# A change to a kernel

A Trainium2 kernel in raw Bass. Each change is traced through the code before it is run; then its result is given, and at the end why.

## The inputs

From the reference program:

~~~python
kernel_name = 'mk_flamingo_gated_d2_seqx_r8_60c9e1'
~~~

The reference program's inputs, by name, type and shape:

~~~text
x: float32 [8, 128, 512]
ctx_4096: float32 [8, 128, 512]
mask_SxS2_bk0: bool [128, 128]
g_xattn: float32 [2]
g_ffn: float32 [2]
L0_xattn_Wq: float32 [512, 4096]
L0_xattn_Wk: float32 [512, 512]
L0_xattn_Wv: float32 [512, 512]
L0_xattn_Wo: float32 [4096, 512]
L0_ffn_gate_w: float32 [512, 8]
L0_ffn_up_w: float32 [512, 1024]
L0_ffn_down_w: float32 [1024, 512]
L0_ffn_fc1_w: float32 [512, 256]
L0_ffn_fc2_w: float32 [256, 512]
L0_ffn_expert_w: float32 [256, 256]
L0_ffn_ln_gamma: float32 [512]
L0_ffn_ln_beta: float32 [512]
L1_xattn_w_q: float32 [512, 512]
L1_xattn_w_k: float32 [128, 512]
L1_xattn_w_v: float32 [128, 512]
L1_xattn_w_out: float32 [512, 512]
L1_ffn_gate_w: float32 [8, 512]
L1_ffn_gate_b: float32 [8]
L1_ffn_expert_w: float32 [8, 512, 512]
L1_ffn_expert_b: float32 [8, 512]
~~~

## The kernel

This version passes the check below. Parts that the changes do not touch are left out, as marked.

~~~python
from contextlib import ExitStack
import concourse.bass as bass
from concourse import mybir
ALU = mybir.AluOpType
ACT = mybir.ActivationFunctionType
F32 = mybir.dt.float32
F32R = mybir.dt.float32r
U8 = mybir.dt.uint8
U32 = mybir.dt.uint32
I32 = mybir.dt.int32
AX_X = mybir.AxisListType.X
AX_XY = mybir.AxisListType.XY
P = 128
B = 8
D = 512
KT = D // P
HALF = 4
# ... lines 18 to 22 left out
STEPS = NQUAD * B
# ... lines 24 to 28 left out
M1 = 4
SLOTS1 = H1 // G1
QUADS1 = 2 * B
SCALE1 = float(D1) ** -0.5
MASKED = -3.0e38
NE = 8
TILES = B + NE - 1
CHOICE = 6
INT = 1024
LAT = 256
IT = INT // P
LT = LAT // P
def program(nc, x, ctxT, mask, g_xattn, g_ffn, Wq, Wk, Wv, Wo, gate0, up_w, down_w, fc1_w, fc2_w,
            latent_w, ln_gamma, ln_beta, wqT, wkT, wvT, woutT, gate1T, gate1_b, expertT, expert_b, out):
    ctx = ExitStack()
    with ctx:
        def sb(name, shape, dt=F32):
            return ctx.enter_context(nc.sbuf_tensor(name, shape, dt))
        def sem(name):
            return ctx.enter_context(nc.semaphore(name))
        PS = ctx.enter_context(nc.psum_tensor("PS", [P, 8, 512], F32))
        bank = [PS[:, k, :] for k in range(8)]
        X = sb("X", [P, B, D])
# ... lines 52 to 57 left out
        raw = sb("raw", [P, 4, 512])
        hrow = sb("hrow", [P, 2, 512])
        V1w = sb("V1w", [P, B * G1 * (D1 + 1) + 32 - (D1 + 1)])
        V1 = V1w[:, 0:B * G1 * (D1 + 1)].rearrange("p (b g d) -> p b g d", b=B, g=G1)
        par1 = sb("par1", [P, 2])
        ident = sb("ident", [P, P])
        iota8 = sb("iota8", [P, NE])
        graw = sb("graw", [P, 4])
        gate = sb("gate", [P, 4])
        stats = sb("stats", [P, 2, 6])
        meanvar = sb("meanvar", [P, B, 2])
        vareps = sb("vareps", [P, B])
        rstd = sb("rstd", [P, B])
        mhalf = sb("mhalf", [P, 1])
# ... lines 72 to 77 stand in the diff
        top0 = sb("top0", [P, HALF, 8])
        route = sb("route", [P, B])
        max1 = sb("max1", [P, 2, 16])
        rsum1 = sb("rsum1", [P, 16])
        gb1 = sb("gb1", [P, NE])
        gw1 = sb("gw1", [P, KT, NE])
        logit1 = sb("logit1", [P, NE])
        top1 = sb("top1", [P, 8])
        idx1 = sb("idx1", [P, 8], U32)
        idxf = sb("idxf", [P, 1])
        oneh = sb("oneh", [P, B, NE])
        chosen = sb("chosen", [P, B + 1, NE])
# ... lines 90 to 99 left out
        HT = region(0, 8192).rearrange("p (s k t) -> p s k t", s=2, k=KT)
        RA, RB, RC, RD, RE = 8192, 16384, 24576, 32768, 37888
# ... lines 102 to 137 left out
        zeros = region(RD + 4096, 512).bitcast(F32)
        ebias = V1w[0:NE, 0:D]
        table = late[:, 1024:1536]
        before = table[:, 0:P]
# ... lines 142 to 158 left out
        Xscr = nc.dram_tensor("Xscr", [TILES * P, D], F32).ap()
# ... lines 160 to 170 left out
        raw_loaded = [sem(f"raw_loaded{k}") for k in range(4)]
        chunk_hi = sem("chunk_hi")
        late_hi = sem("late_hi")
        step_hi = sem("step_hi")
        ex_hi = sem("ex_hi")
# ... lines 176 to 181 stand in the diff
        ln_lo = sem("ln_lo")
        kv_mm = sem("kv_mm")
        kv_hi = sem("kv_hi")
        kv_lo = sem("kv_lo")
# ... lines 186 to 218 left out
        m_fc2 = sem("m_fc2")
        m_fc2_out = sem("m_fc2_out")
        m_up = sem("m_up")
# ... lines 222 to 225 left out
        m_down = sem("m_down")
# ... lines 227 to 245 left out
        o1_T = sem("o1_T")
# ... lines 247 to 250 left out
        tables_made = sem("tables_made")
        xscr_zero = sem("xscr_zero")
# ... lines 253 to 275 left out
        def kv_jobs(part):
            out = []
            for half in range(2):
                out += [("K", part, h, half) for h in range(KVH)]
                out += [("V", part, half * HALF + b) for b in range(HALF)]
            return out
        JOBS = kv_jobs(0) + [("k1", 0), ("k1", 1), ("v1", 0), ("v1", 1), ("v1t", 0), ("v1t", 1)] + kv_jobs(1)
        HAS_LO = [j[0] in ("K", "V", "k1") for j in JOBS]
        LOS = [sum(HAS_LO[:n + 1]) for n in range(len(JOBS))]
        STORE = [sum(j[0] in "KV" for j in JOBS[:n]) for n in range(len(JOBS))]
# ... lines 286 to 288 left out
        C_WO0 = C_WQ0 + KT
        C_STEP = C_WO0 + QUAD
        C_UP = C_STEP + STEPS - B
# ... lines 292 to 302 stand in the diff
        down_v = down_w.rearrange("(k p) n -> p k n", p=P)
        fc1_v = fc1_w.rearrange("(k p) n -> p k n", p=P)
        fc2_v = fc2_w.rearrange("(k p) n -> p k n", p=P)
# ... lines 306 to 316 left out
        def mlp_chunk(c):
            if c < C_FC:
                k, n = (c - C_UP) // 2, (c - C_UP) % 2 * 512
                return up_v[:, k, n:n + 512], up_r[:, 0, k, n:n + 512], up_r[:, 1, k, n:n + 512], raw[:, c % 4, :]
# ... lines 321 to 325 left out
            if c < C_DOWN:
                k = c - C_FC - 3
                return fc2_v[:, k, :], fc2_r[0][:, k, :], fc2_r[1][:, k, :], raw[:, c % 4, :]
# ... lines 329 to 335 stand in the diff
                return src, hi, lo, dst
            k = c - C_WOUT
            return wout_v[:, k, :], wout_r[:, 0, k, :], wout_r[:, 1, k, :], raw[:, c % 4, :]
# ... lines 339 to 348 left out
        def f32(ap):
            return ap.bitcast(F32)
# ... lines 351 to 382 left out
        def tasks1(k):
            first = (k - 4) // 2 if k % 2 == 0 and 4 <= k <= QUADS1 else None
            second = (k - 5) // 2 if k % 2 == 1 and 5 <= k <= QUADS1 + 1 else None
# ... lines 386 to 395 stand in the diff
                eng.wait_ge(s1_mm, QUADS1)
            if k == 0 and e == 0:
                eng.wait_ge(y1_mm, B)
        def act_rows(u):
# ... lines 400 to 406 stand in the diff
        def _(sp):
            def load_first(a):
                if a >= 8:
                    sp.wait_ge(a_lo, a - 7)
                sp.dma_start(work[:, a % 8, :], first_chunk(a)[0]).then_inc(a_loaded[a % 8], 16)
            def load_raw(c, src, dst=None):
                if c >= 4:
                    sp.wait_ge(chunk_split, c - 3)
                sp.dma_start(raw[:, c % 4, :] if dst is None else dst, src).then_inc(raw_loaded[c % 4], 16)
            def load_late(c):
                src, _, _, dst = mlp_chunk(c)
                load_raw(c, src, dst)
            def load_x(b):
                sp.dma_start(X[:, b, :], x[b]).then_inc(x_loaded[b], 16)
# ... lines 421 to 429 left out
            sp.dma_start(graww, gate0.rearrange("(k p) n -> p k n", p=P)).then_inc(small_loaded, 16)
            sp.dma_start(gw1[:, :, :], gate1T.rearrange("(k p) n -> p k n", p=P)).then_inc(small_loaded, 16)
            sp.dma_start(gb1[:, :], gate1_b.rearrange("(a n) -> a n", a=1).broadcast_to([P, NE])
                         ).then_inc(small_loaded, 16)
            sp.dma_start(mask8[:, :], mask).then_inc(small_loaded, 16)
# ... lines 435 to 442 left out
            def load_K(i, c):
                src = Kscr[bass.ds(i + c // 16, 1), c % B].rearrange("a p s t -> (a p) s t")
                sp.dma_start(f32(Kb[:, c % 2]), src).then_inc(k_loaded[c % 2], 16)
            def load_V(i, c):
                src = Vscr[bass.ds(i + c // 16, 1), c % B].rearrange("a p s k n -> (a p) s k n")
                sp.dma_start(f32(Vb[:, c % 2]), src).then_inc(v_loaded[c % 2], 16)
            for n, job in enumerate(JOBS):
# ... lines 450 to 452 left out
                if s == 28:
                    sp.dma_start(gam, ln_gamma.rearrange("(a n) -> a n", a=1).broadcast_to([P, D])).then_inc(gb_loaded, 16)
                    sp.dma_start(bet, ln_beta.rearrange("(a n) -> a n", a=1).broadcast_to([P, D])).then_inc(gb_loaded, 16)
                    for k in range(QUAD):
                        load_raw(C_WO0 + k, Wo_v[k])
                if s == 30:
                    sp.wait_ge(kv_stored[0], 16 * 2 * 8)
                    for k in range(1, 4):
                        sp.wait_ge(kv_stored[k], 16 * 2 * 7)
                    load_K(0, 0)
                    load_K(0, 1)
                sp.wait_ge(kv_lo, LOS[n])
                for part in range(2):
                    if job[0] == "K":
                        _, cl, h, half = job
                        dst = Kscr[h, half * HALF:(half + 1) * HALF, :, part, cl * P:(cl + 1) * P].rearrange("b p t -> p b t")
                        src = stage[:, s % 4, part, :].rearrange("p (b t) -> p b t", b=HALF)
                    else:
                        _, cl, b = job
                        dst = Vscr[:, b, :, part, cl, :].rearrange("h p n -> p h n")
                        src = stage[:, s % 4, part, :].rearrange("p (h n) -> p h n", h=KVH)
                    sp.dma_start(dst, f32(src)).then_inc(kv_stored[s % 4], 16)
                if s in (5, 6):
                    load_raw(C_WQ0 + s - 3, Wq_v[s - 3, :, 0:512])
            def load_step_chunk(i, c):
# ... lines 478 to 482 left out
                sp.wait_ge(chunk_split, C_STEP + 16 * i + c - 3)
                sp.dma_start(raw[:, (C_STEP + c) % 4, :], src).then_inc(raw_loaded[(C_STEP + c) % 4], 16)
            for s in range(4):
                sp.wait_ge(kv_stored[s], 16 * 2 * 8)
            def step(i, c):
                n = number(i, c)
                if n is None or n < STEPS:
                    if n is None or n >= 2:
                        sp.wait_ge(o_mm, 16 * i + c - 1)
                    load_V(i, c)
                if n is None or 1 <= n < STEPS - 1:
                    sp.wait_ge(s_mm, 2 * (16 * i + c))
# ... lines 495 to 497 left out
                elif n < STEPS:
                    load_late(C_UP + n - (STEPS - B))
            steps_of(sp, step)
            for c in range(C_UP + 8, C_EX):
                load_late(c)
            def load_expert(c):
                if c - 4 >= C_POOL:
                    sp.wait_ge(ex_lo, c - 3 - C_POOL)
# ... lines 506 to 514 stand in the diff
                sp.dma_start(xs_raw[:, j % 4, :], Xscr[j * P:(j + 1) * P]).then_inc(xs_loaded[j % 4], 16)
            sp.wait_ge(scattered, 16 * B)
            for j in range(4):
                load_tile(j)
            for j in range(TILES):
                if j + 4 < TILES:
                    sp.wait_ge(xs_T, j + 1)
                    load_tile(j + 4)
                sp.wait_ge(y_copied, j + 1)
                sp.dma_start(Yscr[j * P:(j + 1) * P], ys[:, j % 4, :]).then_inc(y_stored[j % 4], 16)
            for b in range(B):
                sp.wait_ge(e_acc, b + 1)
                sp.dma_start(out[b], X[:, b, :]).then_inc(out_stored, 16)
            sp.wait_ge(out_stored, 16 * B)
        @block.gpsimd
        def _(pool):
# ... lines 531 to 542 left out
            def ln_power(t):
                b = t % B
                pool.wait_ge(ln_stat, t + 1)
                pool.tensor_tensor(rstd[:, b:b + 1], vareps[:, b:b + 1], mhalf[:, :], ALU.pow).then_inc(ln_rstd, 1)
            own = [0]
            def split(src, hi, lo):
                pool.tensor_copy(hi, src).then_inc(chunk_hi, 1)
                own[0] += 1
                pool.wait_ge(chunk_hi, own[0])
                pool.tensor_tensor(lo, src, f32(hi), ALU.subtract).then_inc(chunk_split, 1)
            def split_static(c, src, hi, lo):
                pool.wait_ge(raw_loaded[c % 4], 16 * (c // 4 + 1))
# ... lines 555 to 561 stand in the diff
            split_static(0, raw_as(0, KT), wk1_r[:, 0], wk1_r[:, 1])
            split_static(1, raw_as(1, KT), wv1_r[:, 0], wv1_r[:, 1])
            for t in range(4, B):
                ln_power(t)
            for k in range(KT):
                c = C_WQ0 + k
                split_static(c, raw[:, c % 4, :], Wq_r[:, 0, 0, k, :], Wq_r[:, 0, 1, k, :])
            pool.wait_ge(kv_mm, len(JOBS) - HALF)
            for h in range(QUAD):
                c = C_WO0 + h
                split_static(c, raw[:, c % 4, :], Wo_r[:, 0, 0, h, :], Wo_r[:, 0, 1, h, :])
            def step(i, c):
# ... lines 574 to 581 left out
                if n is None or n < STEPS - B:
                    hi, lo = step_chunk(c)
                    pool.wait_ge(step_hi, 16 * i + c + 1)
                    pool.tensor_tensor(lo, raw[:, (C_STEP + c) % 4, :], f32(hi), ALU.subtract).then_inc(chunk_split, 1)
# ... lines 586 to 595 left out
            for u in range(IT):
                late_low(C_DOWN + u)
            pool.wait_ge(gb_made, 2)
            pool.wait_ge(ln_row, 2 * B)
            for b in range(B):
                pool.tensor_tensor(X[:, b, :], X[:, b, :], bet, ALU.add).then_inc(xbeta, 1)
            for b in range(HALF):
                z_power(b)
# ... lines 604 to 629 stand in the diff
                pool.tensor_tensor(sc, sc, max1[:, k % 2, 8 * half:8 * half + 8].unsqueeze(2).broadcast_to([P, 8, P]),
                                   ALU.subtract).then_inc(s1_sub, 1)
            for k in range(QUADS1 + 2):
# ... lines 633 to 641 stand in the diff
                    table_link(pool.affine_select(out=before, in_=ones, compare_op=ALU.is_gt, fill=0.0, base=0,
                                                  pattern=[[1, P]], channel_multiplier=-1))
                    table_link(pool.affine_select(out=earlier, in_=earlier, compare_op=ALU.is_gt, fill=0.0, base=0,
                                                  pattern=[[1, NE], [-1, NE]], channel_multiplier=0))
                    table_link(pool.iota(starts, pattern=[[P, NE]], base=0, channel_multiplier=0,
                                         allow_small_or_imprecise_dtypes=True))
# ... lines 648 to 658 stand in the diff
                pool.wait_ge(xn_rows, b + 1)
                pool.indirect_dma_start(Xscr, bass.IndirectOffsetOnAxis(slot[:, b:b + 1], 0), work[:, b, :], None
                                        ).then_inc(scattered, 16)
            for k in range(4):
                pool.wait_ge(y_stored[k], 16 * len(range(k, TILES, 4)))
# ... lines 664 to 668 left out
        def _(act):
            def first_hi(a):
                act.wait_ge(a_loaded[a % 8], 16 * (a // 8 + 1))
                act.copy(first_chunk(a)[1], work[:, a % 8, :]).then_inc(a_hi, 1)
            def job_hi(n):
# ... lines 674 to 690 left out
                act.copy(dst, src).then_inc(kv_hi, 1)
            def ln_high(t):
                b = t % B
                act.wait_ge(ln_T, t + 1)
                act.copy(HT[:, 0, :, b * P:(b + 1) * P], lnbank(t).rearrange("p (k t) -> p k t", k=KT)).then_inc(ln_hi, 1)
# ... lines 696 to 703 left out
            act.copy(gw[:, 0], graww).then_inc(gatew_hi, 1)
# ... lines 705 to 716 left out
            def late_high(c):
                _, hi, _, src = mlp_chunk(c)
                act.wait_ge(raw_loaded[c % 4], 16 * (c // 4 + 1))
                act.copy(hi, src).then_inc(late_hi, 1)
            def q_high(index, h, half):
                act.wait_ge(q_mm, index + 1)
                act.activation(qT[:, half, 0, h, :], bank[6 + h % 2], ACT.Copy, scale=SCALE0).then_inc(q_hi, 1)
# ... lines 724 to 727 left out
            def step(i, c):
                n = number(i, c)
                if n is None or n >= 2:
                    act.wait_ge(o_mm, 16 * i + c - 1)
                    act.copy(OT[:, 0, :], bank[4]).then_inc(o_hi, 1)
                if n is None or n < STEPS:
                    for h in range(QUAD):
# ... lines 735 to 738 left out
                        e = act.activation(prob[:, c % 2, h * KEYS:(h + 1) * KEYS],
                                           bank[h // 2][:, (h % 2) * KEYS:(h % 2 + 1) * KEYS], ACT.Exp,
                                           bias=nmax[:, c % 2, h:h + 1], accum_out=psumr[:, c % 2, h:h + 1])
                        if h % 2:
                            e.then_inc(s_exp, 1)
                if n is None or n < STEPS - QUAD:
                    act.wait_ge(q_mm, 16 * i + c + QUAD + 1)
                    act.activation(qT[:, (c // QUAD + 1) % 2, 0, c % QUAD, :], bank[6 + c % 2], ACT.Copy,
                                   scale=SCALE0).then_inc(q_hi, 1)
                if (n is None or n >= 1) and (n is None or n <= STEPS):
# ... lines 749 to 751 left out
                    for k in range(2):
                        act.wait_ge(p_T, 2 * (16 * i + c - 1) + k + 1)
                        act.copy(PT[:, 0, k, :], bank[2 + k]).then_inc(pt_hi, 1)
                if n is not None and n >= STEPS - 4:
                    ln_high(B + n - (STEPS - 4))
                if n is None or n < STEPS - B:
# ... lines 758 to 762 left out
                    act.wait_ge(raw_loaded[slot], 64 * i + 16 * ((C_STEP + c) // 4 + 1))
                    act.copy(step_chunk(c)[0], raw[:, slot, :]).then_inc(step_hi, 1)
# ... lines 765 to 776 left out
            for half in range(2):
# ... lines 778 to 780 left out
                act.copy(logitT, bank[3][0:NE, :]).then_inc(m_gate_row, 1)
# ... lines 782 to 784 left out
                for k in range(LT):
                    act.wait_ge(m_xl, 4 * half + k + 1)
                    act.copy(xlT[:, 0, k, :], bank[k]).then_inc(m_xl_hi, 1)
# ... lines 788 to 790 left out
                def act_high(u):
                    act.wait_ge(m_sq, u + 1)
                    act.copy(actT[:, 0, u % IT, :], act_rows(u)).then_inc(m_sq_hi, 1)
                def act_relu(u):
                    if not half:
                        late_high(C_DOWN + u)
                    act.wait_ge(m_up, u + 1)
# ... lines 798 to 807 left out
                for k in range(LT):
                    act.wait_ge(m_xl, 4 * half + LT + k + 1)
                    act.copy(eoT[:, 0, k, :], bank[k]).then_inc(m_xl_hi, 1)
# ... lines 811 to 813 left out
                for u in range(u0 + 2, u0 + IT):
# ... lines 815 to 817 left out
                act_high(u0 + IT - 1)
            act.wait_ge(m_up, 2 * IT)
            for k in range(KT):
                late_high(C_WQ1 + k)
            def q1_high(n):
                half, m = n // M1, n % M1
# ... lines 824 to 844 stand in the diff
                    if k >= 1:
                        act.wait_ge(o1_mm, 2 * (k - 1) + half + 1)
                    act.copy(PT1[:, 2 * half + a, :], bank[4 + a]).then_inc(p1_copy, 1)
            def exp1(k, half):
                act.wait_ge(s1_sub, 2 * k + half + 1)
                act.activation(scores1(k, half), scores1(k, half), ACT.Exp).then_inc(s1_exp, 1)
# ... lines 851 to 856 stand in the diff
            for k in range(QUADS1 + 3):
                first, second, _ = tasks1(k)
                if 1 <= k <= QUADS1:
# ... lines 860 to 872 stand in the diff
                if 1 <= k <= QUADS1:
                    act.wait_ge(o1_mm, 2 * k)
# ... lines 875 to 889 stand in the diff
                    act.wait_ge(e_mm, j - 1)
                act.copy(XST[:, j % 2, 0], bank[4 + j % 2].rearrange("p (k t) -> p k t", k=KT)).then_inc(xs_hi, 1)
            act.wait_ge(b1_mm, B)
            tile_high(0)
            for j in range(TILES):
                if j + 1 < TILES:
# ... lines 896 to 899 left out
                act.copy(ys[:, j % 4, :], bank[j % 4]).then_inc(y_copied, 1)
        @block.vector
        def _(dve):
# ... lines 903 to 907 left out
            def first_lo(a):
                _, hi, lo = first_chunk(a)
                dve.wait_ge(a_hi, a + 1)
                dve.tensor_tensor(lo, work[:, a % 8, :], f32(hi), ALU.subtract).then_inc(a_lo, 1)
            def ln_stats(t):
# ... lines 913 to 917 left out
                dve.tensor_scalar(vareps[:, b:b + 1], meanvar[:, b, 1:2], LN_EPS, None, ALU.add).then_inc(ln_stat, 1)
            def ln_rows(t):
                b = t % B
                dve.wait_ge(ln_rstd, t + 1)
                if t % B >= 2:
                    dve.wait_ge(ln_T, t - 1)
                dve.tensor_scalar(hrow[:, t % 2, :], X[:, b, :], meanvar[:, b, 0:1], rstd[:, b:b + 1],
                                  ALU.subtract, ALU.mult).then_inc(ln_row, 1)
            def ln_low(t):
                b = t % B
                hi, lo = hilo(HT, A, slice(b * P, (b + 1) * P))
                dve.wait_ge(ln_hi, t + 1)
                dve.tensor_tensor(lo, lnbank(t).rearrange("p (k t) -> p k t", k=KT), f32(hi), ALU.subtract).then_inc(ln_lo, 1)
            def job_lo(n):
# ... lines 932 to 934 left out
                if JOBS[n][0] == "k1":
                    t = JOBS[n][1] * 512
                    hi, lo = hilo(KT1, slice(t, t + 512))
                else:
                    hi, lo = stage[:, STORE[n] % 4, 0, :], stage[:, STORE[n] % 4, 1, :]
                dve.tensor_tensor(lo, kv_bank(n), f32(hi), ALU.subtract).then_inc(kv_lo, 1)
# ... lines 941 to 952 left out
            dve.tensor_tensor(gw[:, 1], graww, f32(gw[:, 0]), ALU.subtract).then_inc(gatew_lo, 1)
# ... lines 954 to 974 left out
            def q_low(index, h, half):
                dve.wait_ge(q_hi, index + 1)
                dve.scalar_tensor_tensor(out=qT[:, half, 1, h, :], in0=bank[6 + h % 2], scalar=SCALE0,
                                         in1=f32(qT[:, half, 0, h, :]), op0=ALU.mult, op1=ALU.subtract).then_inc(q_lo, 1)
# ... lines 979 to 984 left out
            for v in (gam, bet):
                dve.tensor_scalar(v, v, gate[:, 2:3], None, ALU.mult).then_inc(gb_made, 1)
# ... lines 987 to 1045 left out
            for half in range(2):
# ... lines 1047 to 1076 left out
                for b in range(HALF):
                    r = half * HALF + b
                    dve.wait_ge(m_fc2, r + 1)
                    dve.tensor_scalar(work[:, b, :], bank[4 + b % 2], route[:, r:r + 1], None, ALU.mult).then_inc(m_fc2_out, 1)
# ... lines 1081 to 1087 left out
                if half:
                    dve.tensor_scalar(maskr, mask8[:, :], 1.0, -MASKED, ALU.subtract, ALU.mult).then_inc(mask_made, 1)
# ... lines 1090 to 1108 left out
            def q1_low(n):
                half, m = n // M1, n % M1
                hi, lo = hilo(qT1[:, half], m)
                dve.wait_ge(q1_hi, n + 1)
                dve.scalar_tensor_tensor(out=lo, in0=q1_bank(n), scalar=SCALE1, in1=f32(hi),
                                         op0=ALU.mult, op1=ALU.subtract).then_inc(q1_lo, 1)
# ... lines 1115 to 1138 left out
            def slot_rows(b):
                if b == 0:
                    dve.wait_ge(p1_T, 4 * QUADS1)
                    dve.wait_ge(o1_back, QUADS1)
                dve.tensor_scalar(work[:, b, :], X[:, b, :], meanvar[:, b, 0:1], rstd[:, b:b + 1],
                                  ALU.subtract, ALU.mult).then_inc(xn_rows, 1)
            link(dve.memset(chosen[:, 0, :], 0.0))
            dve.wait_ge(mask_made, 1)
            def mask_add(k, half):
                dve.wait_ge(s1_mm, k + 1)
                if k >= 2:
                    dve.wait_ge(p1_T, 4 * (k - 2) + 2 * half + 2)
                    if half:
                        dve.wait_ge(o1_back, k - 1)
                dve.tensor_tensor(heads1(scores1(k, half)), heads1(PS[:, 2 * half:2 * half + 2, :]),
                                  f32(maskr).unsqueeze(1).broadcast_to([P, 8, P]), ALU.add).then_inc(s1_add, 1)
# ... lines 1155 to 1159 left out
            def rows(k):
# ... lines 1161 to 1167 left out
                dve.tensor_tensor(hrow[:, b % 2, :].rearrange("p (g h d) -> p h g d", g=G1, h=SLOTS1)[:, 2 * pair:2 * pair + 2],
                                  out1()[:, :, 0:D1].rearrange("p (h g) d -> p h g d", h=2),
                                  rsum1[:, :].rearrange("p (h g) -> p h g", h=2).unsqueeze(3).broadcast_to([P, 2, G1, D1]), ALU.mult
                                  ).then_inc(o1_row, 1)
            def rowsT_low(b):
                dve.wait_ge(o1_hi, b + 1)
                dve.tensor_tensor(OT1[:, b % 2, 1], task_bank(b).rearrange("p (k t) -> p k t", k=KT), f32(OT1[:, b % 2, 0]),
                                  ALU.subtract).then_inc(o1_lo, 1)
            def residual1(b):
                dve.wait_ge(y1_mm, b + 1)
                dve.scalar_tensor_tensor(out=X[:, b, :], in0=task_bank(b), scalar=gate[:, 1:2], in1=X[:, b, :],
# ... lines 1179 to 1189 stand in the diff
                    if third is not None:
                        choose(third, n)
                if k < QUADS1:
                    mask_add(k, 0)
                part(0)
# ... lines 1195 to 1216 stand in the diff
                part(5)
                if first is not None:
# ... lines 1219 to 1225 stand in the diff
            dve.tensor_tensor(ebias_r[:, 1], ebias, f32(ebias_r[:, 0]), ALU.subtract).then_inc(eb_lo, 1)
            for part in range(1, CHOICE):
                choose(B - 1, part)
            dve.wait_ge(tables_made, 6)
# ... lines 1230 to 1234 left out
            link(dve.tensor_tensor(sq, tiles_of.unsqueeze(1).broadcast_to([P, NE, NE]), earlier, ALU.mult))
# ... lines 1236 to 1239 left out
            link(dve.tensor_tensor(sq, sq, oneh[:, :, :], ALU.mult))
            link(dve.tensor_reduce(slotf, sq, AX_X, ALU.add))
            dve.tensor_copy(slot[:, :], slotf).then_inc(slots_made, 1)
            slot_rows(B - 1)
            tl = routing[:, 0:TILES * NE].rearrange("p (j e) -> p j e", j=TILES)
            link(dve.tensor_tensor(tl, first_of.unsqueeze(1).broadcast_to([P, TILES, NE]),
                                   iota_tiles.unsqueeze(2).broadcast_to([P, TILES, NE]), ALU.is_le))
            link(dve.tensor_reduce(blockf, tl, AX_X, ALU.add))
            link(dve.tensor_scalar(blockf, blockf, -1.0, float(NE + 1), ALU.mult, ALU.add))
            dve.tensor_copy(tile_block[0:1, 0:TILES], blockf[0:1, :]).then_inc(blocks_made, 1)
            for b in range(B):
# ... lines 1251 to 1257 stand in the diff
                                         op0=ALU.mult, op1=ALU.add).then_inc(b1_acc, 1)
            for j in range(TILES):
                dve.wait_ge(xs_hi, j + 1)
                dve.tensor_tensor(XST[:, j % 2, 1], bank[4 + j % 2].rearrange("p (k t) -> p k t", k=KT),
                                  f32(XST[:, j % 2, 0]), ALU.subtract).then_inc(xs_lo, 1)
            dve.wait_ge(b1_acc, B)
            for b in range(B):
                dve.wait_ge(yrow_loaded[b], 16)
                dve.scalar_tensor_tensor(out=X[:, b, :], in0=work[:, b, :], scalar=gate[:, 3:4], in1=X[:, b, :],
                                         op0=ALU.mult, op1=ALU.add).then_inc(e_acc, 1)
        @block.tensor
        def _(pe):
            def ln_transpose(t):
                if t < 3 * B and t % B >= 2:
                    pe.wait_ge(ln_lo, t - 1)
                pe.wait_ge(ln_row, t + 1)
# ... lines 1274 to 1278 left out
            def job(n):
# ... lines 1280 to 1288 left out
                if kind == "K":
                    _, part, h, half = JOBS[n]
# ... lines 1291 to 1295 left out
                elif kind == "V":
                    _, part, b = JOBS[n]
# ... lines 1298 to 1317 left out
            pe.wait_ge(chunk_split, 2)
# ... lines 1319 to 1329 left out
            pe.wait_ge(chunk_split, C_WO0)
# ... lines 1331 to 1398 left out
            def latent(half):
                pe.wait_ge(chunk_split, C_FC + 2)
# ... lines 1401 to 1403 left out
            def latent_expert(half):
                pe.wait_ge(chunk_split, C_FC + 3)
# ... lines 1406 to 1409 left out
            def latent_out(half):
                pe.wait_ge(chunk_split, C_FC + 5)
                pe.wait_ge(m_xl_lo, 4 * half + 2 * LT)
                for b in range(HALF):
# ... lines 1414 to 1417 left out
                    mm.then_inc(m_fc2, 1)
            def up(half, first, last):
                pe.wait_ge(chunk_split, C_UP + 8)
                for v in range(first, last):
# ... lines 1422 to 1432 left out
                    mm.then_inc(m_up, 1)
            def down(b):
                if b % HALF < 2:
                    pe.wait_ge(m_fc2_out, HALF * (b // HALF + 1))
                else:
                    pe.wait_ge(z_stat, b - 1)
                for k in range(IT):
                    if b % HALF == 0:
                        pe.wait_ge(chunk_split, C_DOWN + k + 1)
                        pe.wait_ge(m_sq_lo, IT * (b // HALF) + k + 1)
                    mm = product(pe, bank[4 + b % 2], tokens(actT, k, (b % HALF) * P, P), hilo(down_r, k), k == 0, k == IT - 1)
                mm.then_inc(m_down, 1)
# ... lines 1445 to 1448 left out
            pe.wait_ge(ln_lo, B + HALF)
# ... lines 1450 to 1459 left out
            pe.wait_ge(m_relu, IT)
# ... lines 1461 to 1471 left out
            up(1, 2, IT)
            for b in range(HALF, B):
                down(b)
            ln_transpose(2 * B + 4)
            def queries1(n):
                half, m = n // M1, n % M1
                if n < M1:
                    pe.wait_ge(m_relu, 2 * IT)
                elif n < M1 + 2:
                    pe.wait_ge(z_stat, B)
                else:
# ... lines 1483 to 1489 stand in the diff
                    pe.wait_ge(ln_lo, 3 * B)
                queries1(n)
                if n < M1 - 1:
                    ln_transpose(2 * B + 5 + n)
            def scores(k):
                b, half, bb = k // 2, k // 2 // HALF, k // 2 % HALF
                if k == 0:
                    pe.wait_ge(q1_lo, M1)
# ... lines 1498 to 1500 left out
                if k == B:
                    pe.wait_ge(q1_lo, 2 * M1)
# ... lines 1503 to 1511 left out
            def probs_T(k, half):
                pe.wait_ge(s1_exp, 2 * k + half + 1)
                if k == 0 and half == 0:
                    pe.wait_ge(q1_lo, 2 * M1)
# ... lines 1516 to 1543 left out
            def rows_T(b):
# ... lines 1545 to 1549 left out
                else:
                    pe.wait_ge(s1_add, 2 * QUADS1)
                for k in range(KT):
                    mm = pe.transpose(task_bank(b)[:, k * P:(k + 1) * P], hrow[:, b % 2, k * P:(k + 1) * P], ident[:, :])
# ... lines 1554 to 1560 stand in the diff
            def norm_T(b):
                pe.wait_ge(y1_acc, b + 1)
                ln_transpose(3 * B + b)
            def gate1(b):
                pe.wait_ge(g1_xt, b + 1)
                for k in range(KT):
                    mm = pe.matmul(task_bank(b)[:, 0:NE], hrow[:, b % 2, k * P:(k + 1) * P], gw1[:, k, :],
                                   start=k == 0, stop=k == KT - 1)
                mm.then_inc(g1_mm, 1)
            for k in range(QUADS1 + 3):
                first, second, _ = tasks1(k)
# ... lines 1572 to 1599 left out
            pe.wait_ge(tables_made, 6)
# ... lines 1601 to 1628 left out
            pe.wait_ge(chunk_split, C_POOL)
            pe.wait_ge(ex_lo, C_ALL - C_POOL)
# ... lines 1631 to 1674 left out
~~~

## The check

Each version is built for the chip and then run in the instruction-level simulator with its race detector on. The run must end, and the outputs must be finite and agree with the reference within bounds. A version can fail by a data race, a semaphore race, a deadlock, NaN or inf, wrong values, a read of memory that it has not written, or a refusal by the build. The simulator fills memory that was never written with NaN and refuses most reads of bytes that still belong to an earlier tile. The race detector takes semaphore waits and drains, with what follows from them, as order. Queue order serves between TensorE's matmuls and transposes, except in the row-tile case below; on another engine it does not order a compute instruction's write after an earlier compute instruction's read, whatever the distance. It also counts as data races, when nothing orders them, two engines on one PSUM bank and 32-partition quadrant, reads included; two matmuls from different row tiles of one tiling mode into one bank and quadrant; and two Pool instructions in which different Q7 cores both read or both write the same 16 partitions, the cores being counted from each operand's start partition. A wait on an engine's compute instruction covers its earlier compute instructions. Most reads of SBUF or PSUM bytes last written under another tensor's name are refused, padding included.

## Change 1, to the kernel above

~~~diff
--- before.py
+++ after.py
@@ -72,6 +72,7 @@
         zmv = sb("zmv", [P, B, 2])
         zve = sb("zve", [P, B])
         zrs = sb("zrs", [P, B])
+        nbias = sb("nbias", [P, B])
         nmax = sb("nmax", [P, 2, QUAD])
         psumr = sb("psumr", [P, 2, QUAD])
         rinv = sb("rinv", [P, 2, QUAD])
@@ -176,6 +177,7 @@
         chunk_split = sem("chunk_split")
         ln_stat = sem("ln_stat")
         ln_rstd = sem("ln_rstd")
+        ln_bias = sem("ln_bias")
         ln_row = sem("ln_row")
         ln_T = sem("ln_T")
         ln_hi = sem("ln_hi")
@@ -292,11 +294,19 @@
         C_FC = C_UP + 8
         C_DOWN = C_FC + 5
         C_WQ1 = C_DOWN + IT
-        C_WOUT = C_WQ1 + KT
-        C_EX = C_WOUT + KT
-        C_POOL = C_EX + 7 * KT
-        C_ALL = C_EX + NE * KT
-        ORDER = [6, 5, 7, 3, 2, 1, 4, 0]
+        C_EX = C_WQ1 + KT
+        N_EARLY = 2 * KT
+        C_WOUT = C_EX + N_EARLY
+        C_REST = C_WOUT + KT
+        C_ALL = C_REST + NE * KT - N_EARLY
+        C_POOL = C_ALL - KT
+        ORDER = [5, 3, 6, 7, 2, 1, 4, 0]
+        def late_number(c):
+            return c - C_UP + 1 if c < C_EX else c - C_UP + 1 - N_EARLY
+        def expert_number(c):
+            return c - C_EX if c < C_WOUT else c - C_EX - KT
+        def chunk_of(n):
+            return C_EX + n if n < N_EARLY else C_EX + KT + n
         Wq_v = Wq.rearrange("(k p) n -> k p n", p=P)
         Wo_v = Wo.rearrange("(h p) n -> h p n", p=P)
         up_v = up_w.rearrange("(k p) n -> p k n", p=P)
@@ -329,7 +339,7 @@
             if c < C_WQ1:
                 k = c - C_DOWN
                 return down_v[:, k, :], down_r[:, 0, k, :], down_r[:, 1, k, :], raw[:, c % 4, :]
-            if c < C_WOUT:
+            if c < C_EX:
                 k = c - C_WQ1
                 hi, lo = [wq1_r[:, part, k, :].rearrange("p (h g d) -> p g h d", h=SLOTS1, g=G1) for part in range(2)]
                 src, dst = [ap.rearrange("p (g h d) -> p g h d", g=G1, h=SLOTS1) for ap in (wq1_v[:, k, :], raw[:, c % 4, :])]
@@ -386,10 +396,14 @@
             third = (k - 6) // 2 if k % 2 == 0 and 6 <= k <= QUADS1 + 2 else None
             return first, second, third
         def expert_chunk(c):
-            e, k = ORDER[(c - C_EX) // KT], (c - C_EX) % KT
+            e, k = ORDER[expert_number(c) // KT], expert_number(c) % KT
             return ex_v[e, k], Ex[e][:, 0, k, :], Ex[e][:, 1, k, :]
         def expert_block_free(eng, c):
-            e, k = ORDER[(c - C_EX) // KT], (c - C_EX) % KT
+            e, k = ORDER[expert_number(c) // KT], expert_number(c) % KT
+            if k == 0 and e == 5:
+                eng.wait_ge(m_up, 2 * IT)
+            if k == 0 and e == 3:
+                eng.wait_ge(m_down, B)
             if k == 0 and e == 2:
                 eng.wait_ge(s1_mm, QUADS1 // 2)
             if k == 0 and e in (1, 4):
@@ -400,7 +414,7 @@
             return work[:, u % 2, :] if u % IT < 2 else hrow[:, u % 2, :]
         def up_bank(u):
             return bank[(2, 3, 2, 3, 0, 1, 2, 3)[u % IT]]
-        EX_STEPS = [(2 * max(k - 1, 0), 2 * k) for k in range(11)] + [(20, 20)] * 5 + [(20, 22), (22, 24), (24, 28)]
+        EX_STEPS = [(8, 8)] + [(7 + k, 8 + k) for k in range(1, 13)] + [(20, 20)] * 3 + [(20, 22), (22, 24), (24, 28)]
         A = slice(None)
         block = ctx.enter_context(nc.Block())
         @block.sync
@@ -506,9 +520,16 @@
                     sp.dma_start(raw[:, c % 4, :], expert_chunk(c)[0]).then_inc(raw_loaded[c % 4], 16)
                 else:
                     load_raw(c, expert_chunk(c)[0])
-            for c in range(C_EX, C_ALL):
+            for c in range(C_EX, C_WOUT):
                 load_expert(c)
-                if c == C_EX + 6 * KT:
+            for c in range(C_WOUT, C_REST):
+                load_late(c)
+            sp.wait_ge(tables_made, 1)
+            for j in range(TILES):
+                sp.dma_start(Xscr[j * P:(j + 1) * P], zeros).then_inc(xscr_zero, 16)
+            for c in range(C_REST, C_ALL):
+                load_expert(c)
+                if c == chunk_of(6 * KT):
                     sp.wait_ge(o1_mm, 2 * QUADS1)
                     sp.dma_start(ebias, expert_b).then_inc(eb_loaded, 16)
             def load_tile(j):
@@ -555,7 +576,7 @@
                 split(src, hi, lo)
             def late_low(c):
                 _, hi, lo, src = mlp_chunk(c)
-                pool.wait_ge(late_hi, c - C_UP + 1)
+                pool.wait_ge(late_hi, late_number(c))
                 pool.tensor_tensor(lo, src, f32(hi), ALU.subtract).then_inc(chunk_split, 1)
             for t in range(4):
                 ln_power(t)
@@ -604,26 +625,28 @@
                 ln_power(2 * B + b)
             for k in range(KT):
                 late_low(C_WQ1 + k)
+            pool.wait_ge(m_fc2, B)
+            pool.memset(zeros, 0.0).then_inc(tables_made, 1)
+            def expert_low(n):
+                c = chunk_of(n)
+                _, hi, lo = expert_chunk(c)
+                pool.wait_ge(ex_hi, n + 1)
+                pool.tensor_tensor(lo, raw[:, c % 4, :], f32(hi), ALU.subtract).then_inc(chunk_split, 1)
             for b in range(HALF, B):
                 z_power(b)
                 ln_power(2 * B + b)
-            pool.wait_ge(m_down, B)
-            pool.memset(zeros, 0.0).then_inc(tables_made, 1)
-            pool.wait_ge(tables_made, 1)
-            for j in range(TILES):
-                pool.dma_start(Xscr[j * P:(j + 1) * P], zeros).then_inc(xscr_zero, 16)
-                if j == TILES // 2:
-                    for k in range(KT):
-                        late_low(C_WOUT + k)
+                expert_low(b - HALF)
+            for n in range(KT, N_EARLY):
+                expert_low(n)
+            def norm_bias(b):
+                pool.wait_ge(ln_rstd, 3 * B + b + 1)
+                pool.tensor_scalar(nbias[:, b:b + 1], meanvar[:, b, 0:1], rstd[:, b:b + 1], -1.0, ALU.mult, ALU.mult
+                                   ).then_inc(ln_bias, 1)
             steps_made = [1]
             def table_link(ins):
                 steps_made[0] += 1
                 ins.then_inc(tables_made, 1)
                 pool.wait_ge(tables_made, steps_made[0])
-            def expert_low(c):
-                _, hi, lo = expert_chunk(c)
-                pool.wait_ge(ex_hi, c - C_EX + 1)
-                pool.tensor_tensor(lo, raw[:, c % 4, :], f32(hi), ALU.subtract).then_inc(chunk_split, 1)
             def shift1(k, half):
                 sc = heads1(scores1(k, half))
                 pool.wait_ge(s1_max, 2 * k + half + 1)
@@ -633,9 +656,12 @@
                 if k < QUADS1:
                     for half in range(2):
                         shift1(k, half)
+                if k < KT:
+                    late_low(C_WOUT + k)
                 first = tasks1(k)[0]
                 if first is not None:
                     ln_power(3 * B + first)
+                    norm_bias(first)
                 if k == QUADS1:
                     pool.wait_ge(o1_mm, 2 * QUADS1)
                     table_link(pool.memset(table[:, :], 1.0))
@@ -648,11 +674,12 @@
                     table_link(pool.iota(iota_tiles, pattern=[[1, TILES]], base=0, channel_multiplier=0,
                                          allow_small_or_imprecise_dtypes=True))
                 if k < QUADS1 + 1:
-                    for c in range(*EX_STEPS[k]):
-                        expert_low(C_EX + c)
+                    for n in range(*EX_STEPS[k]):
+                        expert_low(n)
             ln_power(4 * B - 1)
-            for c in range(C_EX + EX_STEPS[QUADS1 + 1][0], C_POOL):
-                expert_low(c)
+            norm_bias(B - 1)
+            for n in range(EX_STEPS[QUADS1 + 1][0], (NE - 1) * KT):
+                expert_low(n)
             pool.wait_ge(slots_made, 1)
             pool.wait_ge(xscr_zero, 16 * TILES)
             for b in range(B):
@@ -824,21 +851,24 @@
                 act.wait_ge(q1_mm, n + 1)
                 act.activation(qT1[:, half, 0, m, :], q1_bank(n), ACT.Copy, scale=SCALE1
                                ).then_inc(q1_hi, 1)
+            def expert_high(n):
+                c = chunk_of(n)
+                expert_block_free(act, c)
+                act.wait_ge(raw_loaded[c % 4], 16 * (c // 4 + 1))
+                act.copy(expert_chunk(c)[1], raw[:, c % 4, :]).then_inc(ex_hi, 1)
+            for n in range(KT):
+                expert_high(n)
             for n in range(2 * M1):
                 if n < M1:
                     ln_high(2 * B + 4 + n)
                 q1_high(n)
+                if n < M1:
+                    expert_high(KT + n)
                 if M1 - 1 <= n < 2 * M1 - 1:
                     part, a = (n - M1 + 1) // 2, (n - M1 + 1) % 2
                     act.wait_ge(par_made, 1)
                     act.wait_ge(m_down, B)
                     act.activation(KD[:, part, a, :], f32(KT1[:, part, :]), ACT.Copy, scale=par1[:, a:a + 1]).then_inc(kd_made, 1)
-            for k in range(KT):
-                late_high(C_WOUT + k)
-            def expert_high(c):
-                expert_block_free(act, c)
-                act.wait_ge(raw_loaded[c % 4], 16 * (c // 4 + 1))
-                act.copy(expert_chunk(c)[1], raw[:, c % 4, :]).then_inc(ex_hi, 1)
             def probs_copy(k, half):
                 for a in range(2):
                     act.wait_ge(p1_T, 4 * k + 2 * half + a + 1)
@@ -851,6 +881,11 @@
             def rowsT_high(b):
                 act.wait_ge(o1_T, b + 1)
                 act.copy(OT1[:, b % 2, 0], task_bank(b).rearrange("p (k t) -> p k t", k=KT)).then_inc(o1_hi, 1)
+            def norm_rows(b):
+                act.wait_ge(ln_bias, b + 1)
+                act.wait_ge(o1_T, b + 1)
+                act.activation(hrow[:, b % 2, :], X[:, b, :], ACT.Identity, bias=nbias[:, b:b + 1], scale=rstd[:, b:b + 1]
+                               ).then_inc(ln_row, 1)
             def normT_copy(b):
                 act.wait_ge(ln_T, 3 * B + b + 1)
                 act.copy(hrow[:, b % 2, :], task_bank(b)).then_inc(g1_xt, 1)
@@ -860,13 +895,18 @@
                     probs_copy(k - 1, 0)
                 if first is not None:
                     rowsT_high(first)
+                if second is not None:
+                    norm_rows(second)
                 if 1 <= k <= QUADS1:
                     probs_copy(k - 1, 1)
                 if second is not None:
                     normT_copy(second)
                 if k == QUADS1 + 1:
                     rowsT_high(B - 1)
+                if k < KT:
+                    late_high(C_WOUT + k)
                 if k == QUADS1 + 2:
+                    norm_rows(B - 1)
                     normT_copy(B - 1)
                 if k < QUADS1:
                     exp1(k, 0)
@@ -875,15 +915,15 @@
                     act.copy(rows1(k - 1), bank[6]).then_inc(o1_copy, 1)
                 if k < QUADS1:
                     exp1(k, 1)
-                for c in range(*EX_STEPS[k]):
-                    expert_high(C_EX + c)
+                for n in range(*EX_STEPS[k]):
+                    expert_high(n)
             act.wait_ge(eb_loaded, 16)
             act.wait_ge(xscr_zero, 16 * TILES)
             act.copy(ebias_r[:, 0], ebias).then_inc(eb_hi, 1)
             act.wait_ge(g1_T, 1)
             act.copy(onehT, PS[0:NE, 6:8, :].rearrange("p a n -> p (a n)")).then_inc(g1_copy, 1)
-            for c in range(C_EX + 7 * KT, C_ALL):
-                expert_high(c)
+            for n in range((NE - 1) * KT, NE * KT):
+                expert_high(n)
             def tile_high(j):
                 act.wait_ge(xs_T, j + 1)
                 if j >= 2:
@@ -1179,11 +1219,6 @@
                                          op0=ALU.mult, op1=ALU.add).then_inc(y1_acc, 1)
                 dve.wait_ge(y1_acc, b + 1)
                 ln_stats(3 * B + b)
-            def norm_rows(b):
-                dve.wait_ge(ln_rstd, 3 * B + b + 1)
-                dve.wait_ge(o1_T, b + 1)
-                dve.tensor_scalar(hrow[:, b % 2, :], X[:, b, :], meanvar[:, b, 0:1], rstd[:, b:b + 1],
-                                  ALU.subtract, ALU.mult).then_inc(ln_row, 1)
             for k in range(QUADS1 + 3):
                 first, second, third = tasks1(k)
                 def part(n):
@@ -1195,22 +1230,16 @@
                 if 2 <= k < QUADS1 + 2:
                     rows(k - 2)
                 part(1)
-                if second is not None:
-                    norm_rows(second)
-                if k == QUADS1 + 2:
-                    slot_rows(0)
-                    slot_rows(1)
-                    norm_rows(B - 1)
                 if k < QUADS1:
                     maxima1(k, 0)
                 part(2)
+                if k < QUADS1:
+                    mask_add(k, 1)
+                part(3)
                 if first is not None:
                     rowsT_low(first)
                 if k == QUADS1 + 1:
                     rowsT_low(B - 1)
-                part(3)
-                if k < QUADS1:
-                    mask_add(k, 1)
                 part(4)
                 if k < QUADS1:
                     maxima1(k, 1)
@@ -1219,7 +1248,7 @@
                     residual1(first)
                 if k == QUADS1 + 1:
                     residual1(B - 1)
-            for b in range(2, B - 1):
+            for b in range(B - 1):
                 slot_rows(b)
             choose(B - 1, 0)
             dve.wait_ge(eb_hi, 1)
@@ -1251,7 +1280,7 @@
                 if b < KT:
                     c = C_POOL + b
                     _, hi, lo = expert_chunk(c)
-                    dve.wait_ge(ex_hi, c - C_EX + 1)
+                    dve.wait_ge(ex_hi, expert_number(c) + 1)
                     dve.tensor_tensor(lo, raw[:, c % 4, :], f32(hi), ALU.subtract).then_inc(ex_lo, 1)
                 dve.wait_ge(b1_mm, b + 1)
                 dve.scalar_tensor_tensor(out=X[:, b, :], in0=bank[6 + b % 2], scalar=gate[:, 3:4], in1=X[:, b, :],
@@ -1483,7 +1512,7 @@
                     pe.wait_ge(q1_lo, n - 1)
                 mm = contract(pe, q1_bank(n), [(tokens(wq1_r, k, m * P, P), tokens(HT, k, half * 512, 512)) for k in range(KT)])
                 mm.then_inc(q1_mm, 1)
-            pe.wait_ge(chunk_split, C_WOUT)
+            pe.wait_ge(chunk_split, C_EX)
             pe.wait_ge(ln_lo, 2 * B + HALF)
             for n in range(2 * M1):
                 if n == M1:
@@ -1554,7 +1583,7 @@
                 mm.then_inc(o1_T, 1)
             def rows_out(b):
                 if b == 0:
-                    pe.wait_ge(chunk_split, C_EX)
+                    pe.wait_ge(chunk_split, C_REST)
                 pe.wait_ge(o1_lo, b + 1)
                 mm = contract(pe, task_bank(b), [(hilo(OT1[:, b % 2], k), hilo(wout_r, k)) for k in range(KT)])
                 mm.then_inc(y1_mm, 1)
~~~

### Trace

1. Hunks in diff order.
 - New SBUF `nbias` [P, 8] and semaphore `ln_bias`.
 - Chunk constants: experts n=0..7 take `C_EX..C_EX+7`, the four `C_WOUT` chunks follow, then `C_REST` holds the remaining 24. `C_POOL = C_ALL - KT`, `ORDER` changes, and three numbering helpers appear.
 - `mlp_chunk` boundary becomes `C_EX`.
 - `expert_chunk` and `expert_block_free` use `expert_number`; there are new waits for blocks 5 and 3.
 - `EX_STEPS` now starts at 8.
 - SP: eight experts, four WOUT loads, 15 zero stores to `Xscr`, then the rest.
 - Pool: `late_number`; earlier memset of `zeros`; experts 0..7 split before the attention loop; WOUT split at k=0..3 inside it; `norm_bias`.
 - ACT: experts 0..7 high parts early, WOUT high parts at k=0..3, `norm_rows` moved here.
 - DVE: `norm_rows` removed, `slot_rows` regrouped, parts reordered, `expert_number` in the `ex_hi` wait.
 - PE: waits `C_EX` and `C_REST`.

2. Numbering. With w = `C_WOUT` = `C_EX`+8, `C_REST` = w+4. `chunk_of(7)` = w-1 and `chunk_of(8)` = `C_EX`+12 = w+4. `expert_number(w+4)` = 12-4 = 8. `C_ALL` = w+28, so `C_POOL` = w+24 and `expert_number(C_POOL)` = 28 = 7*KT. The helpers are mutual inverses. `late_number(w)` = `C_EX - C_UP + 1`, the next `late_hi` count after the last WQ1 chunk. In `load_expert`, `c - 4 >= C_POOL` needs c >= `C_ALL`, so it never holds. These counts agree.

3. Early phase, is there a cycle? ACT does `late_high(C_WQ1 + k)`, then `expert_high(0..3)`; n=0 is block 5 and waits `m_up` 2*IT, which ACT has already awaited just above. n=4 is block 3 and waits `m_down` B; PE runs `down(b)` for all b before `queries1`. PE's query wait is `chunk_split >= C_EX`, met by the WQ1 splits alone. Pool interleaves `expert_low(b - HALF)` after each `z_power`, so `z_power(5)` to `z_power(7)` stand behind the splits of experts 0..2; ACT's high parts of experts 0..3 and their loads wait for no z work of b=4..7. The SP loads of WOUT need only splits of n=4..7. `tables_made` 1 comes from the memset after `m_fc2` B, earlier on Pool than any expert split. No cycle appears.

4. `norm_rows` on ACT: `ACT.Identity` with bias `nbias[:, b:b+1]` and scale `rstd[:, b:b+1]` is func(scale*in+bias), both [P,1] pointer operands, legal. `norm_bias` computes mean*rstd*(-1) after waiting for `ln_rstd` 3*B+b+1, which covers the Pool power write. ACT waits `ln_bias` b+1, so value and order close. At k=5, ACT needs `ln_bias` 1, given by Pool at k=4 after `ln_power(24)`; DVE's `residual1(0)` at k=4 feeds that. ACT `probs_copy(4,1)` comes after, but nothing printed in that chain needs it.

5. DVE lost `dve.wait_ge(ln_rstd, ...)` and the `o1_T` wait. Does `slot_rows(b)` still see `rstd`? It now runs for b=0..6 after the loop, where `choose` for b<=6 has been run; the gate chain goes from ACT's `norm_rows` (after `ln_bias`) through PE. The waits inside `choose` are left out, so only that chain's outline is visible. No fault is established here.

6. The chunk stream. `load_raw(c)` frees slot c%4 by `sp.wait_ge(chunk_split, c - 3)`. That is a count: it says chunk c-4 is split only if splits happen in chunk order. Pool's order around WOUT must be run by hand. `EX_STEPS` = (8,8) at k=0, (8,9) at k=1, (9,10) at k=2, (10,11) at k=3, (11,12) at k=4.
 Pool, in order, with the resulting `chunk_split`:
 k=0: `late_low(w)` → w+1.
 k=1: `late_low(w+1)` → w+2; `expert_low(8)` (chunk w+4) → w+3.
 k=2: `late_low(w+2)` → w+4; `expert_low(9)` → w+5.
 k=3: `late_low(w+3)` → w+6; `expert_low(10)` → w+7.
 So expert 8 is split before chunks w+2 and w+3, out of chunk order.

7. SP against that order. Load w+4 waits w+1: chunk w is split, good. Load w+5 waits w+2: chunk w+1 is split, good. Load w+6 (expert 10) uses slot (w+6)%4 = (w+2)%4 and waits w+3. That value is reached by `expert_low(8)` at k=1, while chunk w+2 in the same slot is unsplit.

8. Does another line hold the load back? SP's earlier waits are `tables_made` 1 and the loads themselves; none concerns w+2. The ACT read of w+2 is `late_high(C_WOUT + 2)` at k=2, which follows `expert_high(8)` at k=1 on ACT's queue. `expert_low(8)` waits only `ex_hi` 9, from k=1. ACT's read and Pool's `late_low(w+2)` therefore come after the increment that releases the DMA, with no edge from either read to it. The DMA of expert 10 writes the [P,512] raw slot unordered with both reads.

9. Load w+7 (expert 11) waits w+4, reached by `late_low(w+2)` at k=2, while its slot holds w+3, read at k=3. The same hole occurs. Load w+8 waits w+5, after `expert_low(9)`; chunk w+4 was split long before, so that one is good. From w+6 splits onward, the order is regular again.

10. PE: `rows_out(0)` waits `chunk_split >= C_REST` = w+4, met at k=2 before `late_low(w+3)`. The low part of `wout_r` k=3 is then not covered by this wait. `o1_lo` covers the ACT high part, as `rowsT_high(0)` is at k=4; the Pool low part at k=3 has no closing line visible. The intervening PE lines are left out, so this ranks as possible.

11. Weighing. The overwrite of a raw slot in steps 7 and 8 follows from fixed queue orders and counts on every schedule: the releasing increment always precedes the protected reads. It is met around k=1 to 2 of the attention loop, before `rows_out(0)`. Accumulated wrong values would be consequences or companions. The forecast is a data race on `raw`, between SP's load of expert 10 and the reads of WOUT chunk 2.

Verdict before the run: it fails with a data race (chance of passing: 4 in 100).

### Result

The version failed with a data race.

~~~text
RaceCondition: Single-core race (core 0)
READ(raw) without proper synchronization with prior op WRITE(raw) that updates raw_loaded1 to 432, but this READ only waited on raw_loaded1 >= 416. The prior op is SDMA packets on HWDGE queue of SP (qSPDynamicHW) engines 0,1,2,3,4,5,6,7,8,9,10,11,12,13,14,15 (#344 on engine 0).
Prior Instruction I-671 :  SP DMACopy wait:S[chunk_split]>=102 out=[dt.float32@raw_set+512:[[2048, 128], [1, 512]]] in=[dt.float32@in_expertT_set+1703936:[[512, 128], [1, 512]]] queue=qSPDynamicHW mode=Copy oob_is_err=True cce_op=AluOpType.bypass single_packet=False ant_dge_precooked=True  update:S[raw_loaded1]+=16
Current Instruction I-2994 : ACT TensorCopy wait:S[raw_loaded1]>=416 out=[dt.float32r@arena_set+1024:[[36864, 128], [1, 512]]] in=[dt.float32@raw_set+512:[[2048, 128], [1, 512]]]  update:S[late_hi]++1
~~~

## Trying a fix

Steps 6 to 9 found it. I-671 loads expert 10, chunk w+6 = 105, after chunk_split 102, raising raw_loaded1 to 432; I-2994 is ACT's read of WOUT chunk 101, awaiting 416. EX_STEPS must start expert 8 at k=3, after the last WOUT split, restoring chunk order; this also settles step 10.

~~~diff
--- before.py
+++ after.py
@@ -415,5 +415,5 @@
         def up_bank(u):
             return bank[(2, 3, 2, 3, 0, 1, 2, 3)[u % IT]]
-        EX_STEPS = [(8, 8)] + [(7 + k, 8 + k) for k in range(1, 13)] + [(20, 20)] * 3 + [(20, 22), (22, 24), (24, 28)]
+        EX_STEPS = [(8, 8)] * 3 + [(5 + k, 6 + k) for k in range(3, 15)] + [(20, 20)] + [(20, 22), (22, 24), (24, 28)]
         A = slice(None)
         block = ctx.enter_context(nc.Block())
~~~

Splits now run w to w+3, then experts, so chunk_split c-3 again frees chunk c-4's slot and C_REST covers all of WOUT. The list keeps 19 entries and reaches 20 before k=16. Experts 16 to 19 move only to k=11 to 14, after their block waits can be met. The run never reached the moved norm_rows and regrouped slot_rows, whose partners are partly left out; they are the main risk. Chance of passing: 80 in 100.

The patched version passed the check.

The run confirms that splitting in chunk order removes the race; the patched version was not run on a chip. It cures the fault and delays experts 8 to 19 by two steps. "`EX_STEPS` must start expert 8 at k=3" is too strong: k=3 is only the earliest step that keeps chunk order while the WOUT splits stay one a step at k=0 to 3 and the chunks keep their numbers. The worry over left-out partners of `norm_rows` did not come true.

## Why change 1 failed

The rule is in `load_raw`: `sp.wait_ge(chunk_split, c - 3)` is a bare count, so it guards the slot of chunk c-4 only if that chunk is among the first c-3 splits, as it is when chunks are split in number order. Before the change Pool and ACT handled all four WOUT chunks ahead of every expert, which kept that order.

A chip could be harmed too: by the Trainium skill's DMA page the issuing sequencer does any semaphore wait and the DMA engines do none. Once SP's counted wait passes, nothing holds the load back, so Wout values could be overwritten before they are read (not run).

The trace in hindsight. The forecast was right. Steps 6 and 7 decided it: `expert_low(8)` lifts the count to w+3 before chunk w+2 is split.

Step 8 is false in "ACT's read and Pool's `late_low(w+2)` therefore come after the increment", and step 11 in "the releasing increment always precedes the protected reads". That holds for Pool's read. `expert_low(8)` waits only for `ex_hi` 9 and ACT's later read does not wait for it, so that read may come before the increment; the pair is simply unordered.

The message settles the w+6 hazard. The w+7 hole of step 9 and the early `C_REST` wait of step 10 were not reported. Both are gone in the patched version, where w+4 is reached only after all four WOUT splits. Steps 5 and 10 rested partly on left-out lines.

To carry over. When loads that share ring slots are renumbered or interleaved, list the consumer's increments in program order and check that no counted wait can be met before the chunk whose slot it frees has been consumed.
